# A change to a kernel

A Trainium2 kernel in raw Bass. Each change is traced through the code before it is run; then its result is given, and at the end why.

## The inputs

From the reference program:

~~~python
kernel_name = 'mk_perceiver_d2_seqx_r4_b8f390'
~~~

The reference program's inputs, by name, type and shape:

~~~text
x: float32 [16, 64, 256]
ctx_1024: float32 [16, 1601, 256]
mask_BxS_ik1: int32 [16, 64]
L0_xattn_Wq: float32 [256, 256]
L0_xattn_bq: float32 [256]
L0_xattn_Wk: float32 [256, 256]
L0_xattn_bk: float32 [256]
L0_xattn_Wv: float32 [256, 256]
L0_xattn_bv: float32 [256]
L0_xattn_Wfc: float32 [256, 256]
L0_xattn_bfc: float32 [256]
L0_attn_W_DQ: float32 [128, 16]
L0_attn_W_UQ: float32 [16, 128]
L0_attn_W_DKV: float32 [256, 16]
L0_attn_W_UKV: float32 [32, 256]
L0_attn_W_QR: float32 [64, 16]
L0_attn_W_KR: float32 [64, 16]
L0_attn_W_O: float32 [16, 16]
L0_attn_q_norm_w: float32 [16]
L0_attn_k_norm_w: float32 [16]
L0_ffn_tile_sigs: float32 [8, 32]
L0_ffn_W: float32 [8, 256, 256]
L0_ffn_b: float32 [8, 256]
L1_xattn_Wq: float32 [256, 256]
L1_xattn_bq: float32 [256]
L1_xattn_Wk: float32 [256, 256]
L1_xattn_bk: float32 [256]
L1_xattn_Wv: float32 [256, 256]
L1_xattn_bv: float32 [256]
L1_attn_W_in: float32 [2056, 256]
L1_attn_conv_w: float32 [512, 1, 4]
L1_attn_conv_b: float32 [512]
L1_attn_A_log: float32 [8, 64]
L1_attn_D: float32 [8]
L1_attn_dt_bias: float32 [8]
L1_attn_W_out: float32 [256, 512]
L1_ffn_gate_w: float32 [64, 256]
L1_ffn_gate_bias: float32 [64]
L1_ffn_We_gate: float32 [64, 256, 128]
L1_ffn_We_up: float32 [64, 256, 128]
L1_ffn_We_down: float32 [64, 128, 256]
L1_ffn_Ws_gate: float32 [256, 128]
L1_ffn_Ws_up: float32 [256, 128]
L1_ffn_Ws_down: float32 [128, 256]
~~~

## The kernel

This version passes the check below. Parts that the changes do not touch are left out, as marked.

~~~python
import math
from contextlib import ExitStack
import numpy as np
import concourse.bass as bass
from concourse import mybir
F32 = mybir.dt.float32
I32 = mybir.dt.int32
BF16 = mybir.dt.bfloat16
ALU = mybir.AluOpType
ACT = mybir.ActivationFunctionType
AX = mybir.AxisListType.X
ds = bass.ds
P = 128
B, S, D = 16, 64, 256
T = B * S
NT = T // P
DH = D // P
NK = 1601
KC = NK // P
# ... lines 20 to 27 left out
E, FE = 64, 128
# ... lines 29 to 36 left out
def wait(eng, sem, value):
    if isinstance(value, int) and value <= 0:
        return
    eng.wait_ge(sem, value)
def perceiver(nc, a, out):
    with ExitStack() as ctx:
        def sb(name, shape, dt=F32, own=ctx, side="left"):
            return own.enter_context(nc.sbuf_tensor(name, shape, dt, side=side))
        def sem(name, own=ctx):
            return own.enter_context(nc.semaphore(name))
        ps = ctx.enter_context(nc.psum_tensor("ps", [P, 8, 512], F32))
# ... lines 48 to 50 left out
        ident = sb("ident", [P, P])
# ... lines 52 to 56 left out
        xn_rows = nc.dram_tensor("xn_rows", (T, D), F32).ap()
        ffn_rows = nc.dram_tensor("ffn_rows_dram", (T, D), F32).ap()
        y_rows = nc.dram_tensor("y_rows", (P * P + T * 8, D), F32).ap()
# ... lines 60 to 123 left out
        def issue(eng, loads):
            for dst, src, s in loads:
                eng.dma_start(dst, src).then_inc(s, 16)
        def joined_weights(l, w, r, banks, st, side):
            wq, wk, bq, bk = (w[k] for k in ("wq", "wk", "bq", "bk"))
            b_turn, b_joined, b_small = banks
            class joined:
# ... lines 131 to 161 left out
                def act_queries(act):
                    act.wait_ge(s_wt, 2 * r + 1)
                    nc.scalar.copy(joined.turned[:].rearrange("p h d -> p (h d)"), ps[:, b_turn, :]).then_inc(s_wf, 1)
                    act.wait_ge(s_wp, 4 * r + 1)
                    nc.scalar.copy(joined.small[:, D + 1:D + 3], ps[:, b_small, D + 1:D + 3])
                    nc.scalar.copy(wq[:].rearrange("p h d -> p (h d)"), ps[:, b_joined, :]).then_inc(s_wc, 1)
                def act_constants(act):
                    act.wait_ge(s_wp, 4 * r + 2)
                    nc.scalar.copy(joined.small[:, 0:D + 1], ps[:, b_small, 0:D + 1]).then_inc(s_wc, 1)
# ... lines 171 to 197 left out
        def load_columns(eng, q, u, ctxT, s):
            eng.dma_start(ctxT[:, u, :, :, :].rearrange("p b h k -> p (b h) k"),
                          a["ctx_T"][ds(q * 4, 4), :, :].rearrange("x p k -> p x k")).then_inc(s[u], 16)
        def load_rows(eng, q, u, ctxN, s):
# ... lines 202 to 204 left out
            eng.dma_start(ctxN[0:KR, u, :, KC, :],
                          a["ctx_1024"][ds(q * 2, 2), KC * P:NK, :].rearrange("b p d -> p b d")).then_inc(s[u], 16)
# ... lines 207 to 233 left out
        def cross_attention(l, weights, masked, bufs, sync_first, sync_second, prep=None, arrive=None):
# ... lines 235 to 253 left out
            first, second, third = (0, 2), (2, 4), (4, 8)
# ... lines 255 to 263 left out
            def vec_queries(dve, tiles, place, counts):
                t0, t1 = tiles
                for e in range(DH):
# ... lines 267 to 269 left out
                    src = ps[:, bank, col:col + (t1 - t0) * P].rearrange("p (j t) -> p j t", j=t1 - t0)
# ... lines 271 to 289 left out
            with nc.Block(no_gpsimd_drain=True) as block:
# ... lines 291 to 301 left out
                def pe_transposes(pe, p, u):
                    pe.wait_ge(s_ex, (p + p0) + 1)
                    for g, (c0, c1) in enumerate(groups):
# ... lines 305 to 308 left out
                        for c in range(c0, c1):
                            k = P if c < KC else KR
                            src = prob[:, u, c:KC * P:KC] if c < KC else prob[:, u, KC * P:NK]
# ... lines 312 to 326 left out
                def pe_ut(pe, p, u):
                    pe.wait_ge(s_un, (p + p0) + 1)
                    wait(pe, s_uc, (p + p0))
                    for h in range(DH):
                        mm = pe.transpose(ps[:, 7, h * P:(h + 1) * P], un[:, u, h * P:(h + 1) * P], ident[:])
# ... lines 332 to 346 left out
                def _(pe):
# ... lines 348 to 354 left out
                    pe_queries(pe, first, place_first)
# ... lines 356 to 362 left out
                    pe_queries(pe, second, place_second, False)
                    pe.wait_ge(s_q2, 6 * r + 4)
                    pe_transposes(pe, 0, 0)
                    def step(p, u, q, qb):
                        pe_scores(pe, p, u, q)
                        if isinstance(p, int) and p == 1:
# ... lines 369 to 372 left out
                        if masked and isinstance(p, int) and p == 2:
                            pe_join_values(pe)
                        pe_pv(pe, p - 1, 1 - u, qb)
                        if isinstance(p, int) and p == 1:
                            pe.wait_ge(s_q2, 6 * r + 6)
                        pe_transposes(pe, p, u)
                        if masked and isinstance(p, int) and p == 2:
                            pe.wait_ge(s_wc, 3)
                        pe_ut(pe, p - 1, 1 - u)
                        if masked and isinstance(p, int) and p == 1:
                            pe.wait_ge(w["loaded2"], w["loads2"])
                            joined.pe_turn(pe, wv, 6)
                        if not (isinstance(p, int) and p < 2):
                            pe_out(pe, p - 2, u)
                    step(1, 1, 0, 0)
                    step(2, 0, 1, 0)
                    with pe.Fori(1, NT // 2 - 1) as i:
                        step(i * 2 + 1, 1, i, i)
                        step(i * 2 + 2, 0, i + 1, i)
                    step(NT - 1, 1, NT // 2 - 1, NT // 2 - 1)
# ... lines 393 to 408 left out
                def vec_max(dve, p, u):
# ... lines 410 to 412 left out
                    nc.vector.scalar_tensor_tensor(en[:, u:u + 1], mx[:, u:u + 1], 1.0 / 16, rowc[:, ds(p, 1)], ALU.mult, ALU.add)
                    dve.drain()
                    nc.vector.tensor_tensor(nb[:, u:u + 1], rowc[:, ds(p, 1)], en[:, u:u + 1], ALU.subtract).then_inc(s_mx, 1)
                def copy_group(eng, op, p, u, g, s):
                    c0, c1 = groups[g]
                    eng.wait_ge(s_pt, 4 * (p + p0) + g + 1)
                    if not (isinstance(p, int) and p < 2):
# ... lines 420 to 423 left out
                def vec_norm(dve, p, u):
                    dve.wait_ge(s_pv, (p + p0) + 1)
                    if not (isinstance(p, int) and p < 2):
# ... lines 427 to 430 left out
                def vec_residual(dve, p):
                    dve.wait_ge(s_omm, p + p0 + 1)
                    nc.vector.tensor_tensor(xt[:, ds(p, 1), :], xt[:, ds(p, 1), :], ps[:, 6:7, D:2 * D], ALU.add).then_inc(s_res, 1)
# ... lines 434 to 450 left out
                def _(dve):
# ... lines 452 to 473 left out
                    vec_queries(dve, first, place_first, (1, 2))
                    norm_moments(dve, plan, 1, 5)
                    vec_constants(dve, *first)
                    norm_apply(dve, plan, 1)
                    vec_max(dve, 0, 0)
                    vec_queries(dve, second, place_second, (3, 3))
# ... lines 480 to 482 left out
                    def step(p, u):
                        if masked and isinstance(p, int) and p == 2:
# ... lines 485 to 487 left out
                        if isinstance(p, int) and p == 1:
# ... lines 489 to 492 left out
                        if isinstance(p, int) and p == 2:
                            dve.wait_ge(s_bias, NT * r + NT)
                        if not (isinstance(p, int) and p < 2):
                            vec_residual(dve, p - 2)
                    step(1, 1)
                    step(2, 0)
                    with dve.Fori(1, NT // 2 - 1) as i:
                        step(i * 2 + 1, 1)
                        step(i * 2 + 2, 0)
                    if prep:
                        prep.constants(dve)
                    step(NT - 1, 1)
# ... lines 505 to 515 left out
                def act_exp(act, p, u):
                    act.wait_ge(s_mx, (p + p0) + 1)
                    if not (isinstance(p, int) and p < 2):
# ... lines 519 to 522 left out
                def act_ut(act, p, u):
                    act.wait_ge(s_ut, p + p0 + 1)
                    nc.scalar.copy(UT[:, u, :, :], ps[:, 7, 0:D].rearrange("p (h t) -> p h t", h=DH)).then_inc(s_uc, 1)
                @block.scalar
                def _(act):
# ... lines 528 to 534 left out
                    copy_group(act, nc.scalar.copy, 0, 0, 0, s_pca)
                    copy_group(act, nc.scalar.copy, 0, 0, 2, s_pca)
                    norm_copies(act, plan, 4, NT, late_place)
                    def step(p, u):
                        act_exp(act, p, u)
                        if masked and isinstance(p, int) and p == 2:
                            act.wait_ge(s_wp, 4)
                            nc.scalar.copy(wv[:].rearrange("p h d -> p (h d)"), ps[:, 7, :]).then_inc(s_wc, 1)
                        copy_group(act, nc.scalar.copy, p, u, 0, s_pca)
                        copy_group(act, nc.scalar.copy, p, u, 2, s_pca)
                        act_ut(act, p - 1, 1 - u)
                    step(1, 1)
                    if masked:
                        act.wait_ge(s_wt, 2)
                        nc.scalar.copy(turned[:].rearrange("p h d -> p (h d)"), ps[:, 6, :]).then_inc(s_wf, 1)
                    step(2, 0)
                    with act.Fori(1, NT // 2 - 1) as i:
                        step(i * 2 + 1, 1)
                        step(i * 2 + 2, 0)
                    step(NT - 1, 1)
# ... lines 555 to 560 left out
                def _(pool):
                    def load_q(p, u):
                        if not (isinstance(p, int) and p < 2):
                            pool.wait_ge(s_sc, (p + p0) - 1)
                        nc.gpsimd.tensor_copy(qcur[:, u, :, :], Q2[:, ds(p, 1), :, :].rearrange("p o h t -> p (o h) t")).then_inc(s_qc, 1)
# ... lines 566 to 586 left out
                def _(sp):
                    def step(p, u, last=False):
# ... lines 589 to 591 left out
                        if not (isinstance(p, int) and p < 1):
# ... lines 593 to 595 left out
                    step(0, 0)
                    step(1, 1)
                    sync_second(sp)
                    with sp.Fori(1, NT // 2 - 1) as i:
                        step(i * 2, 0)
                        step(i * 2 + 1, 1)
                    step(NT - 2, 0, True)
# ... lines 603 to 616 left out
        def latent_preparation(w, st, sem):
# ... lines 618 to 640 left out
            class prep:
# ... lines 642 to 652 left out
                choice = own("choice", [1, 8], I32)
                myrank = own("myrank", [NTILE, 1])
                def composites(pe):
# ... lines 656 to 666 left out
                    pe.transpose(ps[:, 4, 3 * P:4 * P], hpad[:].rearrange("p x n -> p (x n)"), ident[:])
# ... lines 668 to 675 left out
                def keep_scores(act):
                    act.wait_ge(s_rs, 1)
                    nc.scalar.copy(order[:].rearrange("p t s -> p (t s)"), ps[:, 7, :])
                def constants(dve):
# ... lines 680 to 686 left out
                    nc.vector.tensor_reduce(fourths[:], ident[:].rearrange("p (x n) -> p x n", n=8), AX, ALU.add)
                    nc.vector.tensor_tensor(prep.hmask[:], c_head[:, 0:4], c_head[:, 4:8], ALU.add)
                    nc.vector.tensor_copy(prep.identb[:], ident[:])
# ... lines 690 to 692 left out
                    for i, x in enumerate((w["qn"], w["kn"])):
                        nc.vector.tensor_tensor(wpick[:, i, :, :], ident[:].rearrange("p (x d) -> p x d", d=16), bc(x[:], 1, 8), ALU.mult)
# ... lines 695 to 698 left out
                    nc.vector.tensor_tensor(ranks[:], ident[0:NTILE, 0:NTILE], rank[0:NTILE, :], ALU.mult)
# ... lines 700 to 730 left out
        def latent_and_ffn(w, prep, x1, sem):
# ... lines 732 to 742 left out
            def latent_attention():
# ... lines 744 to 927 left out
                with nc.Block(no_gpsimd_drain=True) as block:
# ... lines 929 to 938 left out
                    def _(pe):
# ... lines 940 to 951 left out
                        def turn(j):
                            u = j % 2
                            pe.wait_ge(s_ex, j + 1)
                            for g in range(2):
                                wait(pe, s_pc, 2 * j + g - 1)
                                for i in range(4):
                                    mm = pe.transpose(ps[:, 4 + g, i * P:(i + 1) * P],
                                                      sm[:, u, g, i // 2, 2 * (i % 2):2 * (i % 2) + 2, :].rearrange("p h k -> p (h k)"), ident[:])
# ... lines 960 to 1013 left out
                    def _(act):
                        for j in range(NT):
# ... lines 1016 to 1021 left out
                            for g in range(2):
                                act.wait_ge(s_pt, 2 * j + g + 1)
                                nc.scalar.copy(pT[:, u, 4 * g:4 * g + 4, :],
# ... lines 1025 to 1027 left out
            def routed_ffn(first, second, joined):
                st = ExitStack()
                RING = 3
# ... lines 1031 to 1045 left out
                with nc.Block(no_gpsimd_drain=True) as block:
                    def digits_of(eng, u):
                        return eng.value_load(choice[0:1, u // 2:u // 2 + 1], min_val=0, max_val=8 ** 8 - 1)
                    def place(eng, op, u, digits, which, s):
                        wait(eng, s_mm, u - RING + 1)
                        for g in which:
                            t = (digits >> (3 * (4 * (u % 2) + g))) & 7
                            op(wp[:, u % RING, g, :, :], wf[:, ds(t * DH, DH), :]).then_inc(s, 1)
# ... lines 1054 to 1059 left out
                    def _(sp):
                        first(sp)
# ... lines 1062 to 1066 left out
                        second(sp)
# ... lines 1068 to 1093 left out
                    def _(act):
# ... lines 1095 to 1102 left out
                        for u in range(16):
                            if u % 2 == 0:
                                digits = digits_of(act, u)
                            place(act, nc.scalar.copy, u, digits, by_act(u), s_wa)
                            if u in (4, 8):
                                take(act, nc.scalar.copy, u // 2 - 2, s_yo[0])
                            if u == 10:
                                move(0)
                        take(act, nc.scalar.copy, 4, s_yo[0])
                        take(act, nc.scalar.copy, 6, s_yo[0])
# ... lines 1113 to 1138 left out
            ctx_x1, w_x1, first, second = x1()
            arrive = routed_ffn(first, second, w_x1["joined"])
# ... lines 1141 to 1151 left out
        def state_space(w, w_moe, sync_first):
# ... lines 1153 to 1176 left out
            chosen = c_lvl[:].bitcast(I32)
# ... lines 1178 to 1231 left out
            with nc.Block(no_gpsimd_drain=True) as block:
# ... lines 1233 to 1265 left out
                def _(pe):
# ... lines 1267 to 1293 left out
                    def turn(j):
# ... lines 1295 to 1298 left out
                        for c in range(CI):
                            mm = pe.transpose(ps[:, 4 + j % 4, c * P:(c + 1) * P], xc[:, c, j * P:(j + 1) * P], ident[:])
# ... lines 1301 to 1359 left out
                    def out(j, first, last):
                        for c in range(first, last):
# ... lines 1362 to 1364 left out
                    def turn_normalised(p):
                        pe.wait_ge(s_xn, lr * NT + p + 1)
                        wait(pe, s_cp, lr * NT + p - 1 if p >= 2 else 0)
                        for x in range(2):
                            for h in range(DH):
                                mm = pe.transpose(ps[:, turn_banks[p], (2 * x + h) * P:(2 * x + h + 1) * P], xn[:, 2 * p + x, h * P:(h + 1) * P], ident[:])
# ... lines 1371 to 1402 left out
                def _(act):
# ... lines 1404 to 1409 left out
                    def evict(i):
                        act.wait_ge(s_pm, i + 1)
                        src = ps[:, 2 * slot[i]:2 * slot[i] + 2, :].rearrange("p a n -> p (a n)")
                        m = columns[i]
                        c = m % CI
                        if m < CI:
                            nc.scalar.copy(xi[:, c, :, 3:S + 3], src.rearrange("p (b s) -> p b s", s=S)).then_inc(s_ev, 1)
                        elif m < 2 * CI:
                            nc.scalar.activation(sz[:, c, :], src, ACT.Silu).then_inc(s_ev, 1)
                        else:
                            nc.scalar.copy((bT if m < 3 * CI else cT)[:, c, :], src).then_inc(s_ev, 1)
# ... lines 1421 to 1424 left out
                    def decay_quarter(c, q):
                        dst = dec[:, c % 2, 2 * q:2 * q + 2, :, :].rearrange("p j l t -> p (j l t)")
                        if c == 1:
                            act.wait_ge(s_ld[1][q // 2], 32)
                            src = dst
                        else:
                            act.wait_ge(s_lq[q], 32 * (c - 1))
                            act.wait_ge(s_g, (c - 1) * NT // 2)
                            src = stage[c][q].rearrange("p j l t -> p (j l t)")
                        nc.scalar.activation(dst, src, ACT.Exp, scale=aneg[:, c:c + 1]).then_inc(s_e, 1)
                    def begin(g):
                        act.wait_ge(s_g, g + 1)
                        wait(act, s_y, g - 1)
                        nc.scalar.copy(gm[:, g % 2, :, :], two_pairs(g)[:, :, WHOLE:PC]).then_inc(s_gi, 1)
# ... lines 1439 to 1444 left out
                    for c in range(CI):
                        act.wait_ge(s_cv, c + 1)
                        nc.scalar.activation(xc[:, c, :], xc[:, c, :], ACT.Silu).then_inc(s_cs, 1)
# ... lines 1448 to 1455 left out
                    for p in range(NT // 2):
                        act.wait_ge(s_tr, lr * NT + p + 1)
                        nc.scalar.copy(xnT[:, :, 2 * p * P:2 * (p + 1) * P].rearrange("p h (x t) -> p x h t", x=2),
# ... lines 1459 to 1462 left out
                def factors(eng, e, c, h, side, src, s, levels=range(LV)):
                    eng.wait_ge(s_e, exps_for(c, h))
                    for l in levels:
                        w = 32 >> l
                        f = dec[:, c % 2, 4 * h:4 * h + 4, l, :].rearrange("p j (k r w) -> p j k r w", r=2, w=w)[:, :, :, side, :]
                        g = src[:, c, 4 * h * P:(4 * h + 4) * P].rearrange("p (j k r w) -> p j k r w", j=4, r=2, w=w)[:, :, :, side, :]
# ... lines 1469 to 1485 left out
                def _(dve):
# ... lines 1487 to 1520 left out
                    def convolve(c):
# ... lines 1522 to 1524 left out
                        for k in range(3):
                            dve.drain()
                            last = nc.vector.scalar_tensor_tensor(acc, xi[:, c, :, k:k + S], cw[:, 4 * c + k:4 * c + k + 1], acc,
# ... lines 1528 to 1625 left out
        def experts(w):
# ... lines 1627 to 1650 left out
            sloti = own("sloti", [P, 3, NT, 8], I32)
# ... lines 1652 to 1659 left out
            codei = own("codei", [P, P], I32)
            codef = own("codef", [P, P])
            home = own("home", [P, P])
            idxt = own("idxt", [P, P], I32)
            rowt = own("rowt", [P, P], I32)
# ... lines 1665 to 1669 left out
            first = own("first", [P, E])
# ... lines 1671 to 1677 left out
            counti = own("counti", [P, 2], I32)
            count = own("count", [P, 2])
            by_ring = own("by_ring", [P, 2])
            etab = own("etab", [1, 3, P], I32)
            RING = 8
            LEAST, MOST = 4, 12
            LEAST2, MOST2 = 1, E // 16
            trip = own("trip", [1, 2], I32)
            hs = own("hs", [P, 2, FE])
            hh = own("hh", [P, 2, FE])
            hT = own("hT", [P, 2, FE])
            up = own("up", [P, 2, FE])
            ysh = own("ysh", [P, 2, D])
            s_gu2, s_si2, s_hh2, s_ht2, s_hc2, s_dn2, s_yc2, s_ya2 = (sem("shared_" + n) for n in (
                "gate_up", "silu", "hidden", "transposed", "copied", "down", "result_copied", "added"))
# ... lines 1693 to 1701 left out
            with nc.Block(no_gpsimd_drain=True) as block:
                @block.sync
                def _(sp):
                    sp.dma_start(xn_rows.rearrange("(j p) d -> p j d", p=P), xn[:]).then_inc(s_rows, 16)
                @block.tensor
                def _(pe):
# ... lines 1708 to 1714 left out
                    for j in range(NT + 2):
                        if j == NT - 1:
                            count_choices()
                        if j < NT:
                            wait(pe, s_hh2, j - 1)
                            for h in range(DH):
                                mm = pe.matmul(ps[:, 4 + j % 2, 0:2 * FE], xnT[:, h, j * P:(j + 1) * P], wsgu[:, h, :],
                                               start=h == 0, stop=h == DH - 1)
                            mm.then_inc(s_gu2, 1)
                        if 1 <= j < NT + 1:
                            pe.wait_ge(s_hh2, j)
                            wait(pe, s_hc2, j - 1)
                            pe.transpose(ps[:, 6, 0:P], hh[:, (j - 1) % 2, :], ident[:]).then_inc(s_ht2, 1)
                        if j >= 2:
                            pe.wait_ge(s_hc2, j - 1)
                            wait(pe, s_yc2, j - 2)
                            pe.matmul(ps[:, 7, 0:D], hT[:, j % 2, :], wsd[:], start=True, stop=True).then_inc(s_dn2, 1)
                    pe.wait_ge(s_ow, 1)
                    for x in range(3):
                        mm = pe.matmul(ps[0:1, 3, x * P:(x + 1) * P], owner[:, x:x + 1], ident[:], start=True, stop=True)
# ... lines 1735 to 1743 left out
                def _(act):
                    for j in range(NT + 2):
                        if j < NT:
                            act.wait_ge(s_gu2, j + 1)
                            wait(act, s_hh2, j - 1)
                            nc.scalar.copy(up[:, j % 2, :], ps[:, 4 + j % 2, FE:2 * FE])
                            nc.scalar.activation(hs[:, j % 2, :], ps[:, 4 + j % 2, 0:FE], ACT.Silu).then_inc(s_si2, 1)
                        if 1 <= j < NT + 1:
                            act.wait_ge(s_ht2, j)
                            wait(act, s_dn2, j - 2)
                            nc.scalar.copy(hT[:, (j - 1) % 2, :], ps[:, 6, 0:P]).then_inc(s_hc2, 1)
                        if j >= 2:
                            act.wait_ge(s_dn2, j - 1)
                            wait(act, s_ya2, j - 3)
                            nc.scalar.copy(ysh[:, j % 2, :], ps[:, 7, 0:D]).then_inc(s_yc2, 1)
# ... lines 1759 to 1763 left out
                def _(pool):
                    for j in range(NT + 1):
                        if j < NT:
                            pool.wait_ge(s_si2, j + 1)
                            wait(pool, s_ht2, j - 1)
                            nc.gpsimd.tensor_tensor(hh[:, j % 2, :], hs[:, j % 2, :], up[:, j % 2, :], ALU.mult).then_inc(s_hh2, 1)
# ... lines 1770 to 1774 left out
                def _(dve):
# ... lines 1776 to 1847 left out
                    nc.vector.tensor_tensor(first[:], through[:], whole[:], ALU.subtract)
# ... lines 1849 to 1854 left out
                    nc.vector.tensor_scalar(first[:], first[:], float(P), 1.0, ALU.mult, ALU.add)
# ... lines 1856 to 1875 left out
                    nc.vector.tensor_tensor(slot1[:], ps[:, 1, :].rearrange("p (j e) -> p j e", e=E), bc(first[:], 1, NT), ALU.add)
# ... lines 1877 to 1902 left out
                        nc.vector.tensor_tensor(marked[:, u, 1], of_tile[:, u], pairs_of(order8[:, j * 8:(j + 1) * 8]), ALU.mult).then_inc(s_oh, 1)
                    dve.wait_ge(s_et, 1)
                    nc.vector.tensor_copy(etab[:].rearrange("o x t -> o (x t)"), ps[0:1, 3, 0:3 * P])
                    dve.wait_ge(s_im, NT)
                    token, code = ps[:, 4, 0:P], ps[:, 4, P:2 * P]
                    nc.vector.tensor_copy(codei[:], code)
                    dve.drain()
                    nc.vector.tensor_scalar(codei[:], codei[:], 3, None, ALU.arith_shift_right)
                    nc.vector.tensor_copy(home[:], code)
                    dve.drain()
                    nc.vector.tensor_copy(codef[:], codei[:])
                    nc.vector.scalar_tensor_tensor(home[:], token, 8.0, home[:], ALU.mult, ALU.add)
                    dve.drain()
                    nc.vector.scalar_tensor_tensor(home[:], codef[:], float(8 * P - 8), home[:], ALU.mult, ALU.add)
                    dve.drain()
                    nc.vector.tensor_tensor(rowt[:], home[:], c_spare[:], ALU.max)
                    nc.vector.tensor_scalar(idxt[:], home[:], float(-P * P), 0.0, ALU.add, ALU.max)
                    dve.drain()
# ... lines 1921 to 1937 stand in the diff
            s_wl2 = [sem(f"tile_second_weights_loaded{m}") for m in range(RING)]
# ... lines 1939 to 1949 stand in the diff
            def halves_rounds(eng):
                return LEAST2 + eng.value_load(trip[0:1, 1:2], min_val=0, max_val=MOST2 - LEAST2)
            def run_rounds(eng, one, first, last):
                pairs = (last - first - 1) >> 1
                with eng.Fori(0, pairs) as q:
                    for r in range(2):
                        one(q * 2 + (first + r))
                with eng.Fori(first + pairs * 2, last) as g:
                    one(g)
            def run(eng, step, lag):
                for n in range(PEEL):
                    step(n, n % RING, n // RING, lambda k, n=n: n >= k)
                rounds = whole_rounds(eng) + halves_rounds(eng)
                def one(g):
                    for m in range(RING):
                        step(g * RING + m, m, g, lambda k: True)
# ... lines 1966 to 2055 stand in the diff
                        k, third = i // 3, i % 3
                        if third == 0:
                            nc.vector.tensor_tensor(pick[:], slot1[:], bc(slots8[:, :, k], 2, E), ALU.is_equal)
                        elif third == 1:
                            nc.vector.tensor_tensor(pick[:], pick[:], cwt[:], ALU.mult)
                        else:
                            nc.vector.tensor_reduce(w8[:, :, k], pick[:], AX, ALU.add)
# ... lines 2063 to 2134 stand in the diff
                        experts_of = [sp.value_load(etab[0:1, x, ds(n, 1)], min_val=0, max_val=E - 1) for x in pairs]
                        wait(sp, s_dn, n - RING + 1)
                        for x, e in zip(pairs, experts_of):
                            dst, signal = (wset2, s_wl2[m]) if x == 2 else (wset, s_wl[m])
                            sp.dma_start(dst[:, m, 0:2, :].rearrange("p h f -> p (h f)"),
                                         a["moe_gate_up"][ds(e, 1), :, :].rearrange("o p f -> p (o f)")).then_inc(signal, 16)
                            sp.dma_start(dst[:, m, 2, :],
                                         a["L1_ffn_We_down"][ds(e, 1), :, :].rearrange("o p f -> p (o f)")).then_inc(signal, 16)
                    for n in range(PEEL):
                        load(n, n % RING, (0,))
                    first = whole_rounds(sp)
                    second = halves_rounds(sp)
                    with sp.Fori(PEEL // RING, first) as g:
                        for m in range(RING):
                            load(g * RING + m, m, (0,))
                    total = first + second
                    with sp.Fori(first, total) as g:
                        for m in range(RING):
                            load(g * RING + m, m, (1, 2))
            rings.close()
            yg = own("yg", [P, NT, 8 * D])
            s_yg = [sem(f"moe_collected{r}") for r in range(NT)]
            s_yl2 = sem("moe_collected_last_choices")
            s_ya = sem("moe_result_added")
            diag = own("diag", [P, NT // 2, 8, P])
            s_dg = sem("moe_weight_diagonals")
            s_ws = sem("moe_weighted_sum")
            with nc.Block(no_gpsimd_drain=True) as block:
# ... lines 2163 to 2170 stand in the diff
                            sp.dma_start(yg[:, j, :], src).then_inc(s_yg[j], 16)
                        else:
                            sp.dma_start(yg[:, j, 0:4 * D], src[:, 0:4 * D]).then_inc(s_yg[j], 16)
                            sp.dma_start(yg[:, j, 4 * D:8 * D], src[:, 4 * D:8 * D]).then_inc(s_yl2, 16)
                @block.tensor
                def _(pe):
                    for j in range(1, NT, 2):
                        pe.wait_ge(s_yg[j], 16)
                        pe.wait_ge(s_dg, j // 2 + 1)
                        for k in range(8):
                            if j == NT - 1 and k == 4:
                                pe.wait_ge(s_yl2, 16)
                            mm = pe.matmul(ps[:, j // 2, 0:D], diag[:, j // 2, k, :], yg[:, j, k * D:(k + 1) * D],
                                           start=k == 0, stop=k == 7)
                        mm.then_inc(s_ws, 1)
                @block.scalar
                def _(act):
                    for j in range(1, NT, 2):
                        for k in range(8):
                            ins = nc.scalar.activation(diag[:, j // 2, k, :], ident[:], ACT.Copy, scale=w8[:, j, k:k + 1])
# ... lines 2191 to 2219 left out
        def x0_first(sp):
            sp.dma_start(ident[:], a["c_ident"]).then_inc(s_const, 16)
# ... lines 2222 to 2232 left out
        def x1_memory():
            bufs1 = context_buffers("x1", x1)
            w_x1, loads_x1 = weights_x1(x1)
            def first(sp):
# ... lines 2237 to 2239 left out
            def second(sp):
                load_columns(sp, 1, 1, bufs1[1], s_ctxT)
                load_rows(sp, 1, 1, bufs1[0], s_ctx)
            return bufs1, w_x1, first, second
# ... lines 2244 to 2260 left out
def _constants():
# ... lines 2262 to 2287 left out
    c["c_col"] = r.astype(f)[:, None].copy()
    c["c_before"] = (r[:, None] < r[None, :]).astype(f)
    tile, row = np.broadcast_to(np.arange(NT), (P, NT)), np.broadcast_to(r[:, None], (P, NT))
    c["c_tok"] = np.stack([tile * P, row, P * P + tile * P * 8, row * 8], 2).reshape(P, 4 * NT).astype(f)
# ... lines 2292 to 2295 left out
def _arrays(inputs):
# ... lines 2297 to 2331 left out
    gate_up = np.concatenate([t["L1_ffn_We_gate"], t["L1_ffn_We_up"]], 2).reshape(E, DH, P, 2 * FE)
    lay["moe_gate_up"] = np.ascontiguousarray(gate_up.swapaxes(1, 2)).reshape(E, P, DH * 2 * FE)
# ... lines 2334 to 2349 left out
~~~

## The check

Each version is built for the chip and then run in the instruction-level simulator with its race detector on. The run must end, and the outputs must be finite and agree with the reference within bounds. A version can fail by a data race, a semaphore race, a deadlock, NaN or inf, wrong values, a read of memory that it has not written, or a refusal by the build. The simulator fills memory that was never written with NaN and refuses most reads of bytes that still belong to an earlier tile. The race detector takes semaphore waits and drains, with what follows from them, as order. Queue order serves between TensorE's matmuls and transposes, except in the row-tile case below; on another engine it does not order a compute instruction's write after an earlier compute instruction's read, whatever the distance. It also counts as data races, when nothing orders them, two engines on one PSUM bank and 32-partition quadrant, reads included; two matmuls from different row tiles of one tiling mode into one bank and quadrant; and two Pool instructions in which different Q7 cores both read or both write the same 16 partitions, the cores being counted from each operand's start partition. A wait on an engine's compute instruction covers its earlier compute instructions. Most reads of SBUF or PSUM bytes last written under another tensor's name are refused, padding included.

## Change 1, to the kernel above

~~~diff
--- before.py
+++ after.py
@@ -1921,17 +1921,18 @@
                     nc.vector.tensor_scalar(idxt[:], idxt[:], 3, None, ALU.arith_shift_right)
             rings = ExitStack()
             ring = lambda name, shape, dt=F32: sb("moe_" + name, shape, dt, own=rings)
-            xg = ring("xg", [P, 4, D])
-            xgT = ring("xgT", [P, 2, DH, P])
+            xg = ring("xg", [P, RING, D])
+            xgT = ring("xgT", [P, 4, DH, P])
             wset = ring("wset", [P, RING, 3, D])
             wset2 = ring("wset_second", [P, RING, 3, D])
-            idx = ring("idx", [P, 4], I32)
-            row = ring("row", [P, 4], I32)
-            ysb = ring("ysb", [P, 4, D])
-            hrow = ring("hrow", [P, 2, FE])
+            idx = ring("idx", [P, RING], I32)
+            row = ring("row", [P, RING], I32)
+            ysb = ring("ysb", [P, RING, D])
+            silu = ring("silu", [P, 4, FE])
+            hidT = ring("hidT", [P, RING, FE])
             s_ic = sem("tile_index_ready")
             s_rw = sem("tile_result_rows_ready")
-            s_ga = [sem(f"tile_gathered{m}") for m in range(4)]
+            s_ga = [sem(f"tile_gathered{m}") for m in range(RING)]
             s_xt = sem("tile_rows_transposed")
             s_xc = sem("tile_rowsT_copied")
             s_wl = [sem(f"tile_weights_loaded{m}") for m in range(RING)]
@@ -1939,11 +1940,9 @@
             s_gu = sem("tile_gate_up")
             s_si = sem("tile_silu")
             s_hh = sem("tile_hidden")
-            s_hx = sem("tile_hidden_transposed")
-            s_hc = sem("tile_hiddenT_copied")
             s_dn = sem("tile_down")
             s_yc = sem("tile_result_copied")
-            s_ys = [sem(f"tile_stored{m}") for m in range(4)]
+            s_ys = [sem(f"tile_stored{m}") for m in range(RING)]
             PEEL = 16
             def whole_rounds(eng):
                 return LEAST + eng.value_load(trip[0:1, 0:1], min_val=0, max_val=MOST - LEAST)
@@ -1966,90 +1965,73 @@
                 run_rounds(eng, one, PEEL // RING, rounds)
                 for r in range(lag):
                     step(rounds * RING + r, r, rounds, lambda k, r=r: k > r)
-            def slots(m, k):
-                return (m - k) % 4, (m - k) % 2
-            def weight_slot(m, k):
-                return (m - k) % RING
+            GU, DOWN, AHEAD = 2, 6, 7
             def turn_of(g, m, k):
-                return g * (RING // 4) + (m - k) // 4
-            def weight_turn(g, m, k):
                 return g + (m - k) // RING
             def early(k):
-                return isinstance(k, int) and k < 4
+                return isinstance(k, int) and k < RING
             with nc.Block(no_gpsimd_drain=True) as block:
                 @block.tensor
                 def _(pe):
                     def transposes(n, m, g):
-                        k, (a4, a2) = n, slots(m, 0)
-                        pe.wait_ge(s_ga[a4], (turn_of(g, m, 0) + 1) * 16)
+                        k, a8, b = n, m % RING, m % 2
+                        pe.wait_ge(s_ga[a8], (turn_of(g, m, 0) + 1) * 16)
                         wait(pe, s_xc, k - 1)
                         for h in range(DH):
-                            mm = pe.transpose(ps[:, a2, h * P:(h + 1) * P], xg[:, a4, h * P:(h + 1) * P], ident[:])
+                            mm = pe.transpose(ps[:, b, h * P:(h + 1) * P], xg[:, a8, h * P:(h + 1) * P], ident[:])
                         mm.then_inc(s_xt, 1)
                     def gate_up(n, m, g, late):
-                        k, (a4, a2) = n - 1, slots(m, 1)
+                        k, a8, a4 = n - GU, (m - GU) % RING, (m - GU) % 4
                         pe.wait_ge(s_xc, k + 1)
-                        aw = weight_slot(m, 1)
-                        pe.wait_ge(s_wl[aw], (weight_turn(g, m, 1) + 1) * 32)
+                        pe.wait_ge(s_wl[a8], (turn_of(g, m, GU) + 1) * 32)
                         if late is not None:
-                            pe.wait_ge(s_wl2[aw], (weight_turn(late, m, 1) + 1) * 32)
-                        wait(pe, s_hh, k - 1)
+                            pe.wait_ge(s_wl2[a8], (turn_of(late, m, GU) + 1) * 32)
+                        wait(pe, s_hh, k - 3)
                         n_ = P if late is None else P // 2
-                        for h in range(DH):
+                        for x in range(2):
                             for c, src in enumerate((wset,) if late is None else (wset, wset2)):
-                                mm = pe.matmul(ps[c * n_:(c + 1) * n_, 2 + a2, 0:2 * FE], xgT[:, a2, h, c * n_:(c + 1) * n_],
-                                               src[:, aw, h, :], start=h == 0, stop=h == DH - 1)
+                                for h in range(DH):
+                                    mm = pe.matmul(ps[:, 2 + a4, x * P + c * n_:x * P + (c + 1) * n_], src[:, a8, h, x * FE:(x + 1) * FE],
+                                                   xgT[:, a4, h, c * n_:(c + 1) * n_], start=h == 0, stop=h == DH - 1)
                         mm.then_inc(s_gu, 1)
-                    def turn_hidden(n, m):
-                        k, (a4, a2) = n - 2, slots(m, 2)
+                    def down(n, m, g, late):
+                        k, a8, b = n - DOWN, (m - DOWN) % RING, (m - DOWN) % 2
                         pe.wait_ge(s_hh, k + 1)
-                        wait(pe, s_hc, k - 1)
-                        pe.transpose(ps[:, 6 + a2, 0:P], hrow[:, a2, :], ident[:]).then_inc(s_hx, 1)
-                    def down(n, m, g, late):
-                        k, (a4, a2) = n - 3, slots(m, 3)
-                        pe.wait_ge(s_hc, k + 1)
-                        aw = weight_slot(m, 3)
                         wait(pe, s_yc, k - 1)
                         n_ = P if late is None else P // 2
                         for c, src in enumerate((wset,) if late is None else (wset, wset2)):
-                            mm = pe.matmul(ps[c * n_:(c + 1) * n_, 4 + a2, 0:D], hT[:, a2, c * n_:(c + 1) * n_], src[:, aw, 2, :],
+                            mm = pe.matmul(ps[c * n_:(c + 1) * n_, 6 + b, 0:D], hidT[:, a8, c * n_:(c + 1) * n_], src[:, a8, 2, :],
                                            start=True, stop=True)
                         mm.then_inc(s_dn, 1)
                     for n in range(PEEL):
                         transposes(n, n % RING, n // RING)
-                        if n >= 1:
+                        if n >= GU:
                             gate_up(n, n % RING, n // RING, None)
-                        if n >= 2:
-                            turn_hidden(n, n % RING)
-                        if n >= 3:
+                        if n >= DOWN:
                             down(n, n % RING, n // RING, None)
                     def one(g):
                         for m in range(RING):
                             transposes(g * RING + m, m, g)
                             gate_up(g * RING + m, m, g, None)
-                            turn_hidden(g * RING + m, m)
                             down(g * RING + m, m, g, None)
                     first = whole_rounds(pe)
                     second = halves_rounds(pe)
                     run_rounds(pe, one, PEEL // RING, first)
                     for m in range(RING):
                         transposes(first * RING + m, m, first)
-                        gate_up(first * RING + m, m, first, 0 if m >= 1 else None)
-                        turn_hidden(first * RING + m, m)
-                        down(first * RING + m, m, first, 0 if m >= 3 else None)
+                        gate_up(first * RING + m, m, first, 0 if m >= GU else None)
+                        down(first * RING + m, m, first, 0 if m >= DOWN else None)
                     with pe.Fori(1, second) as late:
                         g = first + late
                         for m in range(RING):
                             transposes(g * RING + m, m, g)
                             gate_up(g * RING + m, m, g, late)
-                            turn_hidden(g * RING + m, m)
                             down(g * RING + m, m, g, late)
                     total = first + second
-                    gate_up(total * RING, 0, total, second)
-                    for r in range(2):
-                        turn_hidden(total * RING + r, r)
+                    for r in range(DOWN):
+                        if r < GU:
+                            gate_up(total * RING + r, r, total, second)
                         down(total * RING + r, r, total, second)
-                    down(total * RING + 2, 2, total, second)
                 @block.vector
                 def _(dve):
                     def weight_third(i):
@@ -2063,72 +2045,71 @@
                         dve.drain()
                     def step(n, m, g, live):
                         if live(0):
-                            k, (a4, a2) = n, slots(m, 0)
+                            k, a8 = n, m
                             if not early(k):
-                                dve.wait_ge(s_ga[a4], turn_of(g, m, 0) * 16)
-                            nc.vector.tensor_scalar(idx[:, a4:a4 + 1], idxt[:, ds(k, 1)], 0, None, ALU.add).then_inc(s_ic, 1)
-                        if isinstance(n, int) and n == 3:
+                                dve.wait_ge(s_ga[a8], turn_of(g, m, 0) * 16)
+                            nc.vector.tensor_scalar(idx[:, a8:a8 + 1], idxt[:, ds(k, 1)], 0, None, ALU.add).then_inc(s_ic, 1)
+                        if isinstance(n, int) and n == AHEAD - 1:
                             for i in range(8):
                                 weight_third(i)
-                        if live(3):
-                            k, (a4, a2) = n - 3, slots(m, 3)
+                        lag = AHEAD
+                        if live(lag):
+                            k, a4, b = n - lag, (m - lag) % 4, (m - lag) % 2
                             dve.wait_ge(s_xt, k + 1)
-                            wait(dve, s_gu, k - 1)
-                            nc.vector.tensor_copy(xgT[:, a2, :, :], ps[:, a2, 0:D].rearrange("p (h t) -> p h t", h=DH)).then_inc(s_xc, 1)
-                        if live(4):
-                            k, (a4, a2) = n - 4, slots(m, 4)
+                            wait(dve, s_gu, k - 3)
+                            nc.vector.tensor_copy(xgT[:, a4, :, :], ps[:, b, 0:D].rearrange("p (h t) -> p h t", h=DH)).then_inc(s_xc, 1)
+                        lag = AHEAD + GU + 1
+                        if live(lag):
+                            k, a8, a4 = n - lag, (m - lag) % RING, (m - lag) % 4
                             dve.wait_ge(s_si, k + 1)
-                            wait(dve, s_hx, k - 1)
-                            nc.vector.tensor_tensor(hrow[:, a2, :], hs[:, a2, :], ps[:, 2 + a2, FE:2 * FE], ALU.mult).then_inc(s_hh, 1)
-                        if live(5):
-                            k, (a4, a2) = n - 5, slots(m, 5)
-                            dve.wait_ge(s_hx, k + 1)
-                            wait(dve, s_dn, k - 1)
-                            nc.vector.tensor_copy(hT[:, a2, :], ps[:, 6 + a2, 0:P]).then_inc(s_hc, 1)
-                        if live(6):
-                            k, (a4, a2) = n - 6, slots(m, 6)
+                            wait(dve, s_dn, k - 5)
+                            nc.vector.tensor_tensor(hidT[:, a8, :], silu[:, a4, :], ps[:, 2 + a4, P:2 * P], ALU.mult).then_inc(s_hh, 1)
+                        lag = AHEAD + DOWN - 1
+                        if live(lag):
+                            k, a8 = n - lag, (m - lag) % RING
                             if not early(k):
-                                dve.wait_ge(s_ys[a4], turn_of(g, m, 6) * 16)
-                            nc.vector.tensor_scalar(row[:, a4:a4 + 1], rowt[:, ds(k, 1)], 0, None, ALU.add).then_inc(s_rw, 1)
-                        if isinstance(n, int) and 4 <= n < 16:
-                            for i in ((n + 4,) if n < 12 else (2 * n - 8, 2 * n - 7)):
+                                dve.wait_ge(s_ys[a8], turn_of(g, m, lag) * 16)
+                            nc.vector.tensor_scalar(row[:, a8:a8 + 1], rowt[:, ds(k, 1)], 0, None, ALU.add).then_inc(s_rw, 1)
+                        if isinstance(n, int) and 7 <= n < 16:
+                            for i in ((n + 1,) if n < 9 else (2 * n - 8, 2 * n - 7)):
                                 weight_third(i)
-                    run(dve, step, 6)
+                    run(dve, step, AHEAD + DOWN - 1)
                 @block.scalar
                 def _(act):
                     def step(n, m, g, live):
                         if live(0):
-                            k, (a4, a2) = n, slots(m, 0)
+                            k, a4 = n, m % 4
                             act.wait_ge(s_gu, k + 1)
-                            wait(act, s_hh, k - 1)
-                            nc.scalar.activation(hs[:, a2, :], ps[:, 2 + a2, 0:P], ACT.Silu).then_inc(s_si, 1)
-                        if live(2):
-                            k, (a4, a2) = n - 2, slots(m, 2)
+                            wait(act, s_hh, k - 3)
+                            nc.scalar.activation(silu[:, a4, :], ps[:, 2 + a4, 0:P], ACT.Silu).then_inc(s_si, 1)
+                        lag = DOWN - GU
+                        if live(lag):
+                            k, a8, b = n - lag, (m - lag) % RING, (m - lag) % 2
                             act.wait_ge(s_dn, k + 1)
                             if not early(k):
-                                act.wait_ge(s_ys[a4], turn_of(g, m, 2) * 16)
-                            nc.scalar.copy(ysb[:, a4, :], ps[:, 4 + a2, 0:D]).then_inc(s_yc, 1)
-                    run(act, step, 2)
+                                act.wait_ge(s_ys[a8], turn_of(g, m, lag) * 16)
+                            nc.scalar.copy(ysb[:, a8, :], ps[:, 6 + b, 0:D]).then_inc(s_yc, 1)
+                    run(act, step, DOWN - GU)
                 @block.gpsimd
                 def _(pool):
                     def step(n, m, g, live):
                         if live(0):
-                            a4, a2 = slots(m, 0)
                             ready = nc.gpsimd.to_reg(n + 1)
                             pool.wait_ge(s_rows, 16)
                             pool.wait_ge(s_ic, ready)
-                            nc.gpsimd.indirect_dma_start(out=xg[:, a4, :], out_offset=None, in_=xn_rows,
-                                                         in_offset=bass.IndirectOffsetOnAxis(ap=idx[:, a4:a4 + 1], axis=0)
-                                                         ).then_inc(s_ga[a4], 16)
-                        if live(7):
-                            a4, a2 = slots(m, 7)
-                            ready = nc.gpsimd.to_reg(n - 6)
+                            nc.gpsimd.indirect_dma_start(out=xg[:, m, :], out_offset=None, in_=xn_rows,
+                                                         in_offset=bass.IndirectOffsetOnAxis(ap=idx[:, m:m + 1], axis=0)
+                                                         ).then_inc(s_ga[m], 16)
+                        lag = AHEAD + DOWN + 1
+                        if live(lag):
+                            a8 = (m - lag) % RING
+                            ready = nc.gpsimd.to_reg(n - (lag - 1))
                             pool.wait_ge(s_rows, 16)
                             pool.wait_ge(s_yc, ready)
                             pool.wait_ge(s_rw, ready)
-                            nc.gpsimd.indirect_dma_start(out=y_rows, out_offset=bass.IndirectOffsetOnAxis(ap=row[:, a4:a4 + 1], axis=0),
-                                                         in_=ysb[:, a4, :], in_offset=None).then_inc(s_ys[a4], 16)
-                    run(pool, step, 7)
+                            nc.gpsimd.indirect_dma_start(out=y_rows, out_offset=bass.IndirectOffsetOnAxis(ap=row[:, a8:a8 + 1], axis=0),
+                                                         in_=ysb[:, a8, :], in_offset=None).then_inc(s_ys[a8], 16)
+                    run(pool, step, AHEAD + DOWN + 1)
                 @block.sync
                 def _(sp):
                     def load(n, m, pairs):
@@ -2163,8 +2144,8 @@
                 @block.sync
                 def _(sp):
                     rounds = whole_rounds(sp) + halves_rounds(sp)
-                    for m in range(4):
-                        sp.wait_ge(s_ys[m], rounds * (RING // 4 * 16))
+                    for m in range(RING):
+                        sp.wait_ge(s_ys[m], rounds * 16)
                     for j in range(NT):
                         src = y_rows[P * P + j * 8 * P:P * P + (j + 1) * 8 * P, :].rearrange("(p k) d -> p (k d)", k=8)
                         if j < NT - 1:
~~~

### Trace

1. The diff, in order.
 - Ring buffers: xg, ysb, idx and row go from 4 to 8 slots and xgT from 2 to 4. hrow goes; silu (4 slots) and hidT (8 slots) arrive.
 - Semaphores: s_ga and s_ys go from 4 to 8. s_hx and s_hc go.
 - Index helpers: slots, weight_slot and weight_turn go. `turn_of` becomes `g + (m - k) // RING`, `early` becomes k < 8, and GU, DOWN, AHEAD = 2, 6, 7.
 - PE: gate_up swaps its operands and writes banks 2 to 5. turn_hidden goes. down reads hidT and writes banks 6 and 7. The epilogue is rewritten.
 - DVE: copy lags 7, product 10, row 12. weight_third is rescheduled.
 - ACT: result copy lags 4. Pool: store lags 14. The last block waits on 8 s_ys.

2. Space. Rings per partition: xg 8192, xgT 4096, wset 24576, wset2 24576, ysb 8192, silu 2048, hidT 4096, idx and row 64, in all 75840 bytes. After `rings.close()`, yg (8·2048·4 = 65536) and diag (4·8·128·4 = 16384) take 81920. No other release is printed between, and that later allocation already fits, so 75840 fits in the same free space. Semaphores grow by 12 - 6: eight added, two removed.

3. That semaphore figure is misstated: 8 added and 2 removed is +6. The Trainium skill's overview gives 256 semaphores per core; the total lies partly in omitted lines and cannot be formed.

4. Shapes of gate_up. lhsT is `src[:, a8, h, x * FE:(x + 1) * FE]`, 128×128; rhs is xgT, 128×128 or 128×64. Out is [hidden, token] at columns x*128 + c*64. `moe_gate_up` joins gate then up within each h, so x=0 is gate in 0:128 and x=1 is up in 128:256. ACT applies Silu to 0:P and DVE multiplies by P:2P, which match. The product is hidden by token, exactly the stationary operand that down needs, so the removed transpose is not missed.

5. Do the two or four groups in one bank spoil each other? The loop order is x, c, h, so a group's start and its accumulating matmul are adjacent and the group is finished before the next start. The Trainium skill's PSUM page says the start clears bits, not data. Finished columns keep their sums.

6. down in half tiles writes partitions 0:64 and 64:128 of bank 6+b, each with K=128 and one start. These are different column tiles and disjoint quadrants, with no different row tiles.

7. PSUM banks. Transposes of tile n write bank n%2 after s_xc >= n-1, so copy n-2 has read it. gate_up k writes 2+k%4 after s_hh >= k-3, so product k-4 is done, and that product had waited s_si for tile k-4. ACT and DVE on one bank are ordered by `dve.wait_ge(s_si, k + 1)`. down k writes 6+k%2 after s_yc >= k-1, so copy k-2 is done. Only ACT reads banks 6 and 7.

8. SBUF slots.
 - xgT: copy k waits s_gu >= k-3, hence gate_up k-4.
 - silu: waits s_hh >= k-3, hence product k-4.
 - hidT: waits s_dn >= k-5, hence down k-6, stricter than the k-8 needed.
 - ysb and row: for k=8, s_ys[0] >= 16, hence store 0.
 - wset: SP waits s_dn >= n-7, hence down n-8, the last reader of the slot.

9. xg: who holds gather n until transposes n-8 have read the slot? Besides `s_rows`, Pool waits only s_ic >= n+1. DVE's step n-1 runs copy n-8 behind `dve.wait_ge(s_xt, k + 1)`, before idx n. For n=8, step 7 has live(7) true, so s_xt >= 1. AHEAD = 7 makes this exact. idx itself waits s_ga[0] >= 16 at n=8, so the earlier gather has consumed its indices.

10. Turns. At g=2, m=0: gate_up's tile is 14, slot 6, turn 2 + (-2)//8 = 1, wait 64. Two loads of 32 have gone there. DVE's row: k=4, slot 4, turn 2 + (-12)//8 = 0, a run-time wait for 0. Slot 4 has no earlier store, so nothing needs guarding and the wait holds at once. At m=4: k=8, slot 0, turn 1, wait 16. ACT at g=2, m=0: k=12, turn 1, wait 16, store 4.

11. Half rounds. In round `first`, gate_up at m=0,1 and down at m=0..5 handle tiles of the previous full round, and None is passed there. At m=2, s_wl2[0] >= 32. At late=1, m=0: slot 6, turn 0, wait 32. The epilogue has gate_up for r=0,1 at second*32 and down for r=0..5, tiles total*8-6 to total*8-1.

12. Tails of `run`. DVE takes r=0..11: copies for r<7, products r<10, rows r<12, each ending at the last tile. Pool's r=0..13 ends its stores there too. m reaches 13, but live(0) is false, so idx[m] and xg[m] are not indexed; other uses take % RING. For r=3 in the row branch, (3-12)//8 = -2, which is the right turn.

13. Deadlock? PE step n needs gather n, copy n-2 (DVE step n+5), product n-6 (DVE step n+4) and copy n-8 on ACT. DVE step n+5 first issues idx n+5, needing gather n-3, then waits transposes n-2, earlier on PE. Product n-6 at step n+4 needs silu n-6, from PE step n-4. Product n-6 also needs down n-12, PE step n-6. Row at DVE step n waits store n-20, Pool step n-6. ACT step j needs gate_up j (PE j+2), down j-4 (PE j+2) and store j-12 (Pool j+2). Pool step n needs idx n, then result copy n-14 (ACT step n-10, PE step n-8) and row n-14 (DVE step n-2). Does Pool's store at step n block a gather that result needs? PE step n-8 asks only for DVE steps up to n-3. Every edge goes back, no cycle. Peel: DVE step 7 wants transposes 0, needing gather 0 only.

14. Semaphore reuse. The next s_ga[m] increment follows DVE's s_xt wait, which follows PE's wait. The next s_ys increment needs s_yc and s_rw of that tile, after both engines' waits. s_wl's next load follows down. None can be met by a foreign increment.

15. weight_third: n=6 gives 0..7, n=7,8 give 8,9, n=9..15 give 10..23, each third once in order. The drain precedes the step's other work.

16. The last block waits `s_ys[m] >= rounds * 16` on all 8 slots; each slot has one store per round. y_rows is complete and ysb is free before yg overlays it. First readers of silu and hidT follow s_si and s_hh, so no unwritten byte is read.

17. Forecast: no fault found. The riskiest new access is the gather into `xg[:, m, :]` with no direct wait on PE, closed by DVE's `dve.wait_ge(s_xt, k + 1)` one step before idx n. The unformed semaphore total leaves a small doubt.

Verdict before the run: it passes the check (chance of passing: 86 in 100).

### Result

The version read memory that it had not written, or went out of bounds.

~~~text
RuntimeError: Attempt to read data for sbuf tensor moe_ysb (id: 218) accessed memory that's potentially conflicting with
  - moe_diag (line 44, 
~~~

## Trying a fix

The message, cut after `moe_diag (line 44,`, says a read of `moe_ysb` met bytes now belonging to `moe_diag`. Only Pool's store reads `ysb`. After `rings.close()` the last block's ACT writes `diag` with no printed wait for those stores; only SP waits on `s_ys`. The block's end with `no_gpsimd_drain=True` likely leaves stores in flight. Counted from one likely common base, `diag` covers 65536 to 81920. `ysb` formerly ended near 59456, under `yg`; doubling `xg`, `xgT`, `idx`, `row` and `ysb` puts it at 61504 to 69696. A repair can order every store before the first `diag` write. SP's first `yg` load follows all `s_ys` waits, so ACT can wait for it, without a register and whatever the placement. `silu` and `hidT` readers already precede ACT's final `s_dn` wait.

~~~diff
--- before.py
+++ after.py
@@ -2167,4 +2167,5 @@
                 @block.scalar
                 def _(act):
+                    act.wait_ge(s_yg[0], 16)
                     for j in range(1, NT, 2):
                         for k in range(8):
~~~

The chain runs from each store through `s_ys`, SP's wait and the load of `yg[:, 0, :]` to `s_yg[0]` at 16, so no store can still read `ysb` when ACT writes `diag`. Only that load increments `s_yg[0]`, and no printed line makes it depend on `diag`, so no cycle appears. Space and semaphore counts stay unchanged. A left-out writer of the overlaid bytes, or a second hidden fault, is the remaining risk. Chance of passing: 88 in 100.

The patched version passed the check.

The run confirms that ordering ACT behind the stores removes the refusal; on a chip it was not run. With the message, it shows that `ysb` and `diag` overlap and that the block's end did not order the stores before ACT's writes; the counted addresses stay unconfirmed. The patch cures the fault, with a little more order than needed: ACT also waits for the first load of `yg`. Direct `s_ys` waits on ACT would do too.

## Why change 1 failed

The deciding rule is in the Trainium skill's DMA page: a DMA has finished only when its full semaphore count has arrived. Before the change, on the counted layout, all rings lay under `yg`, whose writer waits for `s_ys`. On a chip ACT could overwrite source rows not yet read, and the stores could put diagonals into `y_rows`; not run.

The trace in hindsight. Step 16 went wrong. Its "ysb is free before yg overlays it" holds for sync and `yg` only. It never asked what `diag` overlays, nor whether ACT, its first writer, is ordered after the stores. Step 2 had both totals in hand, 75840 for the rings and 81920 for `yg` plus `diag`, but used them only to see whether they fit. On a common base, 75840 exceeds the 65536 of `yg`, so part of the rings falls under `diag`. Placing each ring by offset would have shown which. Step 17 therefore called a gather the riskiest access when the last stores were.

Step 15 says the drain precedes the step's other work. In the printed code the `weight_third` calls for n = 7 to 15 stand at the end of the step, and at n = 6 they follow the idx write.

To carry over. When buffers in a scope that is closed and reused are enlarged, place old and new tensors by byte offset. For each new overlap check that every engine or DMA that writes the bytes under the new name is ordered after all earlier accesses to them, a DMA's included (here, for ACT's writes after the stores, after their full completion count); a wait on another engine serves only if something orders the writer behind it.
